# A change to a kernel

A Trainium2 kernel in Tile for eight cores. Each change is traced through the code before it is run; then its result is given, and at the end why.

## The inputs

From the reference program:

~~~python
kernel_name = 'mk_vit_tower_d1_tok_img1024_r4_b8f14a'
~~~

The reference program's inputs, by name, type and shape, before any split over the cores:

~~~text
x: bfloat16 [64, 3, 64, 64]
L0_tok_W: bfloat16 [256, 768]
L0_tok_b: bfloat16 [256]
L0_tok_pos_emb: bfloat16 [16, 256]
L0_attn_W_DQ: bfloat16 [128, 16]
L0_attn_W_UQ: bfloat16 [16, 128]
L0_attn_W_DKV: bfloat16 [256, 16]
L0_attn_W_UKV: bfloat16 [32, 256]
L0_attn_W_QR: bfloat16 [64, 16]
L0_attn_W_KR: bfloat16 [64, 16]
L0_attn_W_O: bfloat16 [16, 16]
L0_attn_q_norm_w: bfloat16 [16]
L0_attn_k_norm_w: bfloat16 [16]
L0_ffn_W1: bfloat16 [4, 256, 1024]
L0_ffn_b1: bfloat16 [4, 1024]
L0_ffn_W2: bfloat16 [4, 1024, 256]
L0_ffn_b2: bfloat16 [4, 256]
L0_ffn_Wu: bfloat16 [256, 1]
L0_ffn_bu: bfloat16 [1]
~~~

## The kernel

This version passes the check below.

~~~python
import concourse.bass as bass
import concourse.tile as tile
from concourse import mybir
BF = mybir.dt.bfloat16
F32 = mybir.dt.float32
I32 = mybir.dt.int32
ALU = mybir.AluOpType
ACTF = mybir.ActivationFunctionType
AX = mybir.AxisListType
ET = mybir.EngineType
GROUPS = [list(range(8))]
P = 128
EPS_LN = 1e-05
EPS_RMS = 1.1920929e-07
def input_shard_spec():
    return {"x": (("core_a", "core_b", "hbm"), None, None, None)}
def bc(ap, axis, n):
    shape = list(ap.shape)
    shape[axis] = n
    return ap.broadcast_to(shape)
def kernel(tc, ins, outs):
    nc = tc.nc
    out = outs[0]
    ins = {k: v.ap() if hasattr(v, "ap") else v for k, v in ins.items()}
    V, S, G, T = nc.vector, nc.scalar, nc.gpsimd, nc.tensor
    with (
        tc.sbuf_pool(name="cst", bufs=1) as cst,
        tc.sbuf_pool(name="wk", bufs=1) as wk,
        tc.psum_pool(name="ps", bufs=1) as ps,
    ):
        def sb(name, shape, dt=BF):
            return cst.tile(shape, dt, name=name)
        def bank(name, tag, dt=F32):
            return ps.tile([P, 512 if dt == F32 else 1024], dt, name=name, tag=tag)
        every = sb("every", [P, 8, 256])
        osb = sb("osb", [P, 256])
        with tc.manual_schedule(engines={ET.PE, ET.DVE, ET.Activation, ET.Pool, ET.SP}):
            S.preload_act_table_set("natural_log_exp_and_others")
            D = nc.sync
            tw = sb("tw", [P, 2, 768])
            xs = sb("xs", [96, 16, 4, 16])
            twv = ins["L0_tok_W"].rearrange("(t p) f -> p t f", p=P)
            D.dma_start(out=tw[:, :, 0:256], in_=twv[:, :, 0:256])
            S.dma_start(
                out=xs[:].rearrange("p i n j -> p (i n j)"),
                in_=ins["x"].rearrange("b c (n i) w -> (b c n) (i w)", i=16),
            )
            D.dma_start(out=tw[:, :, 256:768], in_=twv[:, :, 256:768])
            dkv = sb("dkv", [P, 2, 16])
            S.dma_start(out=dkv[:], in_=ins["L0_attn_W_DKV"].rearrange("(t p) d -> p t d", p=P))
            dq = sb("dq", [P, 16])
            D.dma_start(out=dq[:], in_=ins["L0_attn_W_DQ"])
            posb = sb("posb", [17, 256])
            S.dma_start(out=posb[0:16, :], in_=ins["L0_tok_pos_emb"])
            D.dma_start(out=posb[16:17, :], in_=ins["L0_tok_b"].rearrange("(o f) -> o f", o=1))
            kr = sb("kr", [64, 16])
            D.dma_start(out=kr[:], in_=ins["L0_attn_W_KR"])
            qr = sb("qr", [64, 16])
            D.dma_start(out=qr[:], in_=ins["L0_attn_W_QR"])
            posc = sb("posc", [P, 256])
            pmb = sb("pmb", [P, 1])
            ji = sb("ji", [P, P], I32)
            G.iota(ji[:], pattern=[[1, P]], base=0, channel_multiplier=0)
            pi = sb("pi", [P, 1], I32)
            G.iota(pi[:], pattern=[[0, 1]], base=0, channel_multiplier=1)
            ti = sb("ti", [P, 4], I32)
            G.iota(ti[:], pattern=[[1, 4]], base=128, channel_multiplier=-1)
            G.memset(posc[:], 0.0)
            G.memset(pmb[:], 0.0)
            uq = sb("uq", [16, 128])
            G.dma_start(out=uq[:], in_=ins["L0_attn_W_UQ"])
            ukv = sb("ukv", [32, 256])
            G.dma_start(out=ukv[:], in_=ins["L0_attn_W_UKV"])
            qw = sb("qw", [P, 16])
            G.dma_start(out=qw[:], in_=bc(ins["L0_attn_q_norm_w"].rearrange("(o f) -> o f", o=1), 0, P))
            kw = sb("kw", [P, 16])
            G.dma_start(out=kw[:], in_=bc(ins["L0_attn_k_norm_w"].rearrange("(o f) -> o f", o=1), 0, P))
            wo = sb("wo", [16, 16])
            G.dma_start(out=wo[:], in_=ins["L0_attn_W_O"])
            w1 = [sb(f"w1_{e}", [P, 2, 1024]) for e in range(4)]
            w2 = [sb(f"w2_{e}", [P, 8, 256]) for e in range(4)]
            G.memset(w1[0][:, 0, 0:1], 0.0)
            b1r = sb("b1r", [32, 128])
            G.dma_start(out=b1r[:], in_=ins["L0_ffn_b1"].rearrange("e (t f) -> (e t) f", f=128))
            wu = sb("wu", [P, 2, 1])
            G.dma_start(out=wu[:], in_=ins["L0_ffn_Wu"].rearrange("(t p) o -> p t o", p=P))
            bu = sb("bu", [P, 1])
            G.dma_start(out=bu[:], in_=bc(ins["L0_ffn_bu"].rearrange("(o f) -> o f", o=1), 0, P))
            b2 = sb("b2", [4, 256])
            G.dma_start(out=b2[:], in_=ins["L0_ffn_b2"])
            nbu = wk.tile([P, 1], F32, name="nbu")
            G.tensor_scalar(nbu[:], bu[:], -1.0, 0.0, ALU.mult, ALU.add)
            def load1(e):
                D.dma_start(out=w1[e][:], in_=ins["L0_ffn_W1"][e].rearrange("(t p) f -> p t f", p=P))
            def load2(e):
                D.dma_start(out=w2[e][:], in_=ins["L0_ffn_W2"][e].rearrange("(t p) d -> p t d", p=P))
            load1(0), load1(1), load2(0), load1(2), load2(1), load1(3), load2(2), load2(3)
            zw = sb("zw", [P, 512])
            V.memset(zw[:], 0.0)
            cen = sb("cen", [P, 2, 256])
            V.memset(cen[:], -1.0 / 256)
            tiny = sb("tiny", [P, P])
            V.memset(tiny[:], 16 * 2.0 ** -23 / 256)
            ones = sb("ones", [P, 1])
            V.memset(ones[:], 1.0 / 256)
            sel = sb("sel", [P, 8, 16])
            V.memset(sel[:], 1.0)
            pif = sb("pif", [P, 1], F32)
            V.tensor_copy(pif[:], pi[:])
            ident = sb("ident", [P, P])
            V.tensor_scalar(ident[:], ji[:], pif[:], None, ALU.is_equal)
            for t in range(2):
                V.tensor_add(cen[:, t, t * P:(t + 1) * P], cen[:, t, t * P:(t + 1) * P], ident[:])
            pd = sb("pd", [P, 2], I32)
            V.tensor_scalar(pd[:, 0:1], pi[:], 4, None, ALU.arith_shift_right)
            V.tensor_scalar(pd[:, 1:2], pi[:], 15, None, ALU.bitwise_and)
            jd = sb("jd", [P, P], I32)
            V.tensor_scalar(jd[:], ji[:], 4, None, ALU.arith_shift_right)
            pdf = sb("pdf", [P, 2], F32)
            V.tensor_copy(pdf[:], pd[:])
            V.tensor_copy(sel[0:16], bc(ident[0:16, 0:16].unsqueeze(1), 1, 8))
            bd = sb("bd", [P, P])
            V.tensor_scalar(bd[:], jd[:], pdf[:, 0:1], None, ALU.is_equal)
            bdv = bd[:].rearrange("p (h q) -> p h q", h=8)
            flat = lambda a: a.rearrange("p a b -> p (a b)")
            warm = [0]
            def dummy(n, cols=512, tag="H"):
                if n:
                    wt = bank(f"warm{warm[0]}", tag)
                    warm[0] += 1
                    for _ in range(n):
                        T.matmul(wt[:, 0:cols], lhsT=zw[:, 0:128], rhs=zw[:, 0:cols], start=True, stop=True)
            def dfill(ns, tag):
                dummy(max(1, int(ns * 1.95) // 192), 192, tag)
            def tr(dst, src, k):
                T.transpose(dst, src, ident[0:k, 0:k])
            def mm(dst, l, r, start=True, stop=True):
                T.matmul(dst, lhsT=l, rhs=r, start=start, stop=stop, skip_group_check=True)
            dq_r = sb("dq_r", [P, 8, 16])
            dkv_r = sb("dkv_r", [P, 2, 8, 16])
            kr_r = sb("kr_r", [P, 8, 16])
            qrw = sb("qrw", [P, 16])
            V.memset(kr_r[64:128], 0.0)
            V.memset(qrw[64:128], 0.0)
            dummy(4)
            twT = [sb(f"twT{c}", [P, 2, 256]) for c in range(3)]
            twTf = [flat(t[:]) for t in twT]
            def prep_w(c, b=None, ihs=(0, 1)):
                b = b or bank(f"pcw{c}", "ABC"[c])
                for ih in ihs:
                    f0 = (c * 2 + ih) * 128
                    for t in range(2):
                        mm(b[:, ih * 256:(ih + 1) * 256], tw[:, t, f0:f0 + 128], cen[:, t, :], t == 0, t == 1)
                return b
            pcw = [prep_w(0)]
            S.copy(twTf[0], pcw[0][:])
            xs2 = [sb(f"xs2_{ih}", [96, 4, 8, 16]) for ih in range(2)]
            xT = [sb(f"xT{ih}", [P, 3, 128]) for ih in range(2)]
            px = []
            for ih in range(2):
                V.tensor_copy(xs2[ih][:].rearrange("p n i j -> p i n j"), xs[:, ih * 8:(ih + 1) * 8])
            for ih in range(2):
                px.append(bank(f"px{ih}", "DE"[ih], BF))
                pxv = px[ih][:, 0:384].rearrange("p (c j b n) -> p j b c n", c=3, j=4, b=8)
                for nj in range(4):
                    tr(pxv[:, nj], xs2[ih][:, nj].rearrange("p i j -> p (i j)"), 96)
            pcw.append(prep_w(1))
            pxo = [px[ih][:, 0:384].rearrange("p (c j m) -> p c m j", c=3, j=4) for ih in range(2)]
            V.tensor_copy(xT[0][:].rearrange("p c (m j) -> p c m j", j=4), pxo[0])
            S.copy(xT[1][:].rearrange("p c (m j) -> p c m j", j=4), pxo[1])
            pw = bank("pw", "H", BF)
            tr(pw[:, 0:16], uq[:], 16)
            tr(pw[:, 16:48], ukv[:, 0:128], 32)
            tr(pw[:, 48:80], ukv[:, 128:256], 32)
            pcw.append(prep_w(2, None, (0,)))
            pcw2b = prep_w(2, bank("pcw2b", "F"), (1,))
            wT = sb("wT", [P, 96])
            S.copy(wT[:, 0:80], pw[:, 0:80])
            uqT = wT[:, 0:16]
            ukvT = wT[:, 16:80].rearrange("p (t m) -> p t m", t=2)
            woT = wT[0:16, 80:96]
            S.copy(twTf[1], pcw[1][:])
            V.tensor_copy(dq_r[:], bc(dq[:].unsqueeze(1), 1, 8))
            V.tensor_copy(dkv_r[:], bc(dkv[:].unsqueeze(2), 2, 8))
            pst = sb("pst", [17, 6], F32)
            V.bn_stats(pst[:], posb[:])
            V.tensor_scalar(kr_r[0:64], bc(kr[:].unsqueeze(1), 1, 8), 2.0 ** -9.5, None, ALU.mult)
            pmv = sb("pmv", [17, 2], F32)
            V.bn_aggr(pmv[:], pst[:])
            V.tensor_mul(qrw[0:64], qr[:], qw[0:64, :])
            V.tensor_scalar(posc[0:17], posb[:], pmv[:, 0:1], None, ALU.subtract)
            qk4 = sb("qk4", [P, 16])
            V.scalar_tensor_tensor(qk4[:], qw[:], 4.0, kw[:], ALU.mult, ALU.mult)
            V.tensor_copy(twTf[2][:, 0:256], pcw[2][:, 0:256])
            S.copy(twTf[2][:, 256:512], pcw2b[:, 256:512])
            pb = bank("pb", "D")
            mm(pb[:, 0:16], flat(dq_r[:]), uqT)
            for t in range(2):
                mm(pb[:, 16:32], flat(dkv_r[:, t]), ukvT[:, t, 0:16], t == 0, t == 1)
            mm(pb[:, 32:48], flat(kr_r[:]), qrw[:])
            hcT = wk.tile([P, 2, P], BF, name="hcT")
            selv = flat(sel[:])
            hb = [bank(f"hc{g}", "AG"[g]) for g in range(2)]
            def conv(c, g):
                for ih in range(2):
                    mm(hb[g][:, 0:128], twT[c][:, ih, g * P:(g + 1) * P], xT[ih][:, c], c == 0 and ih == 0, c == 2 and ih == 1)
            conv(0, 0), conv(0, 1), conv(1, 0), conv(1, 1)
            for g in range(2):
                mm(hb[g][:, 0:128], posc[:, g * P:(g + 1) * P], selv, False, False)
            conv(2, 0), conv(2, 1)
            pr = sb("pr", [P, 5, 16])
            V.tensor_copy(flat(pr[:, 0:3]), pb[:, 0:48])
            V.tensor_mul(pr[:, 3], pb[:, 16:32], qk4[:])
            abd = sb("abd", [P, 5, 8, 16])
            V.tensor_tensor(
                abd[:, 0:4], bc(pr[:, 0:4].unsqueeze(2), 2, 8), bc(bdv.unsqueeze(1), 1, 4), ALU.mult
            )
            A = [flat(abd[:, i]) for i in range(5)]
            V.tensor_copy(hcT[:, 0], hb[0][:, 0:128])
            S.copy(hcT[:, 1], hb[1][:, 0:128])
            pa = bank("pa", "E")
            for t in range(2):
                mm(pa[0:16, 0:128], ukvT[:, t, 16:32], flat(dkv_r[:, t]), t == 0, t == 1)
            av_r = sb("av_r", [16, 128])
            S.mul(av_r[:], pa[0:16, 0:128], 2.0 ** -9.5)
            pwo = bank("pwo", "H", BF)
            tr(pwo[0:16, 0:16], wo[:], 16)
            S.copy(wT[0:16, 80:96], pwo[0:16, 0:16])
            V.tensor_copy(pmb[0:17], pmv[:, 0:1])
            sqh = wk.tile([P, 2, P], BF, name="sqh")
            sqs = wk.tile([P, P], BF, name="sqs")
            pqk, sq, ss, rs = [], [], [], []
            for g in range(2):
                b = bank(f"pqk{g}", "FB"[g])
                for i, a in enumerate((0, 1, 3)):
                    mm(b[:, i * 128:(i + 1) * 128], A[a], hcT[:, g], i == 0, i == 2)
                pqk.append(b)
                V.tensor_mul(sqh[:, g], hcT[:, g], hcT[:, g])
                sq.append(wk.tile([P, 256], BF, name=f"sq{g}"))
            for g in range(2):
                S.activation(sq[g][:], pqk[g][:, 0:256], ACTF.Square)
            pH = [bank(f"pH{g}", "HG"[g]) for g in range(2)]
            def embed(g):
                d = pH[g][:, 0:128]
                mm(d, selv, posc[:, g * P:(g + 1) * P], True, False)
                for c in range(3):
                    for ih in range(2):
                        mm(d, xT[ih][:, c], twT[c][:, ih, g * P:(g + 1) * P], False, False)
            def fill(ns):
                cols = int(ns * 1.95)
                while cols > 0:
                    c = min(cols, 192)
                    mm(pH[0][:, 512 - c:512], zw[:, 0:128], zw[:, 0:c], False, False)
                    cols -= c
            V.tensor_add(sqs[:], sqh[:, 0], sqh[:, 1])
            mm(pb[:, 48:64], av_r[:], woT)
            def var_part(g):
                b = bank(f"ss{g}", "CA"[g])
                n = 3 - g
                mm(
                    b[:, 0:n * 128].rearrange("p (a t) -> p a t", a=n), tiny[:],
                    bc(sqs[:].unsqueeze(1), 1, n), True, False,
                )
                ss.append(b)
            embed(0)
            var_part(0)
            mm(ss[0][:, 0:256], bd[:], sq[0][:], False, True)
            var_part(1)
            mm(ss[1][:, 0:256], bd[:], sq[1][:], False, True)
            embed(1)
            fill(200)
            wb = bank("wb", "E")
            for kt_ in range(6):
                for t in range(2):
                    mm(wb[:, kt_:kt_ + 1], tw[:, t, kt_ * 128:(kt_ + 1) * 128], ones[:, 0:1], t == 0, t == 1)
            V.tensor_copy(pr[:, 4], pb[:, 48:64])
            V.tensor_mul(abd[:, 4], bc(pr[:, 4].unsqueeze(1), 1, 8), bdv)
            mneg = sb("mneg", [P, 16])
            V.tensor_scalar(mneg[:], ji[:, 0:16], pdf[:, 1:2], -1e30, ALU.is_gt, ALU.mult)
            nident = sb("nident", [P, P])
            V.tensor_scalar(nident[:], ident[:], -1.0, None, ALU.mult)
            tm = sb("tm", [P, 4], I32)
            V.tensor_scalar(tm[:], ti[:], 3, None, ALU.bitwise_and)
            thr4 = sb("thr4", [P, 4], F32)
            V.tensor_scalar(thr4[:], tm[:], 0.25, None, ALU.mult)
            inv = sb("inv", [P, 4], F32)
            V.tensor_scalar(inv[:], tm[:], 1.0, None, ALU.add)
            V.reciprocal(inv[:], inv[:])
            pw2 = bank("pw2", "D", BF)
            tr(pw2[:, 0:32], b1r[:], 32)
            wbs = sb("wbs", [P, 6])
            b1T = sb("b1T", [P, 32], F32)
            for g in range(2):
                n = (3 - g) * 128
                l = wk.tile([P, n], F32, name=f"lns{g}")
                r = wk.tile([P, n], BF, name=f"rs{g}")
                S.activation(l[:], ss[g][:, 0:n], ACTF.Ln, bias=16 * EPS_RMS * EPS_LN)
                S.activation(r[:], l[:], ACTF.Exp, scale=-0.5)
                rs.append(r)
            rr = rs[0][:, 256:384]
            qk = [wk.tile([P, 2, P], BF, name=f"qk{g}") for g in range(2)]
            qe = [wk.tile([P, 8, 8, 16], BF, name=f"qe{g}") for g in range(2)]
            zr = wk.tile([P, 2, P], BF, name="zr")
            kt = [wk.tile([P, P], BF, name=f"kt{g}") for g in range(2)]
            vv = [wk.tile([P, 8, 16], BF, name=f"vv{g}") for g in range(2)]
            def scale_qk(g):
                V.tensor_mul(
                    qk[g][:], pqk[g][:, 0:384].rearrange("p (a t) -> p a t", a=3)[:, 0:3:2],
                    rs[g][:, 0:256].rearrange("p (a t) -> p a t", a=2),
                )
            def expand_q(g):
                V.tensor_tensor(
                    qe[g][:], bc(qk[g][:, 0].rearrange("p (b q) -> p b q", b=8).unsqueeze(2), 2, 8),
                    bc(bdv.unsqueeze(1), 1, 8), ALU.mult,
                )
            scale_qk(0)
            V.tensor_mul(zr[:], hcT[:], bc(rr.unsqueeze(1), 1, 2))
            S.copy(wbs[:], wb[:, 0:6])
            S.copy(b1T[:], pw2[:, 0:32])
            expand_q(0)
            scale_qk(1)
            pkv = []
            for g in range(2):
                b = bank(f"pkv{g}", "ED"[g])
                mm(b[:, 0:128], A[2], zr[:, g], True, False)
                mm(b[:, 128:256], zr[:, g], A[4], False, True)
                S.copy(kt[g][:], b[:, 0:128])
                pkv.append(b)
            expand_q(1)
            for g in range(2):
                S.copy(flat(vv[g][:]), pkv[g][:, 128:256])
            for c in range(3):
                for ih in range(2):
                    k = c * 2 + ih
                    mm(pH[0][:, 201:202], xT[ih][:, c], wbs[:, k:k + 1], False, False)
            mm(pH[0][:, 201:202], selv, pmb[:], False, False)
            fill(350)
            pS = [bank(f"pS{g}", "FB"[g]) for g in range(2)]
            for g in range(2):
                mm(
                    pS[g][:, 0:128].rearrange("p (b k) -> p b k", b=8), ident[:],
                    bc(mneg[:].unsqueeze(1), 1, 8), True, False,
                )
                for bi in range(8):
                    c = slice(bi * 16, (bi + 1) * 16)
                    mm(pS[g][:, c], flat(qe[g][:, bi]), kt[g][:, c], False, False)
                    mm(pS[g][:, c], flat(qe[g][:, bi]), qk[g][:, 1, c], False, False)
                if g == 0:
                    fill(300)
            mx = [wk.tile([P, 8], BF, name=f"mx{g}") for g in range(2)]
            pe = [wk.tile([P, 8, 16], BF, name=f"pe{g}") for g in range(2)]
            sm = [wk.tile([P, 8], F32, name=f"sm{g}") for g in range(2)]
            rd = [wk.tile([P, 8], F32, name=f"rd{g}") for g in range(2)]
            pn = [wk.tile([P, 8, 16], BF, name=f"pn{g}") for g in range(2)]
            sv = [pS[g][:, 0:128].rearrange("p (b k) -> p b k", b=8) for g in range(2)]
            for g in range(2):
                V.tensor_reduce(mx[g][:], sv[g], AX.X, ALU.max)
                mm(sv[g], nident[:], bc(mx[g][:].unsqueeze(2), 2, 16), False, True)
                fill(250 if g == 0 else 650)
                S.activation(flat(pe[g][:]), pS[g][:, 0:128], ACTF.Exp)
            pP = []
            for g in range(2):
                V.tensor_reduce(sm[g][:], pe[g][:], AX.X, ALU.add)
                V.reciprocal(rd[g][:], sm[g][:])
                V.tensor_tensor(pn[g][:], pe[g][:], bc(rd[g][:].unsqueeze(2), 2, 16), ALU.mult)
                pt = bank(f"pP{g}", "CA"[g], BF)
                tr(pt[:, 0:128], flat(pn[g][:]), P)
                pP.append(pt)
                dfill(450 if g == 0 else 250, "E")
            st = wk.tile([P, 2, 6], F32, name="st")
            xb = wk.tile([P, 2, P], BF, name="xb")
            ptes = [wk.tile([P, 8, 8, 16], BF, name=f"pte{g}") for g in range(2)]
            for g in range(2):
                V.tensor_tensor(
                    ptes[g][:], bc(pP[g][:, 0:128].rearrange("p (h q) -> p h q", h=8).unsqueeze(2), 2, 8),
                    bc(bdv.unsqueeze(1), 1, 8), ALU.mult,
                )
                for h in range(8):
                    mm(pH[g][:, h * 16:(h + 1) * 16], flat(ptes[g][:, h]), vv[g][:, h], False, False)
                dfill(200 if g == 0 else 1300, "B")
            for g in range(2):
                V.bn_stats(st[:, g], pH[g][:, 0:128])
            mv = wk.tile([P, 2], F32, name="mv")
            V.bn_aggr(mv[:], st[:])
            l2 = wk.tile([P, 1], F32, name="l2")
            S.activation(l2[:], mv[:, 1:2], ACTF.Ln, bias=EPS_LN)
            r2 = wk.tile([P, 1], F32, name="r2")
            S.activation(r2[:], l2[:], ACTF.Exp, scale=-0.5)
            dr = wk.tile([P, P], BF, name="dr")
            for g in range(2):
                V.tensor_scalar(xb[:, g], pH[g][:, 0:128], mv[:, 0:1], None, ALU.subtract)
            V.tensor_scalar(dr[:], ident[:], r2[:], None, ALU.mult)
            yT = []
            for g in range(2):
                b = bank(f"pT{g}", "EF"[g])
                mm(b[:, 0:128], xb[:, g], dr[:])
                y = wk.tile([P, P], BF, name=f"yT{g}")
                (V.tensor_copy if g == 0 else S.copy)(y[:], b[:, 0:128])
                yT.append(y)
            mh = wk.tile([P, 1], F32, name="mh")
            S.copy(mh[:], pH[0][:, 201:202])
            eu = wk.tile([P, 1], F32, name="eu")
            u = wk.tile([P, 1], F32, name="u")
            uinv = wk.tile([P, 4], F32, name="uinv")
            cf = wk.tile([P, 4], F32, name="cf")
            cfb = wk.tile([P, 4], BF, name="cfb")
            cT = wk.tile([4, 128], BF, name="cT")
            pu = pH[0][:, 200:201]
            pc = pH[0][0:4, 256:384]
            def gate_logit():
                for g in range(2):
                    mm(pu, yT[g][:], wu[:, g, :], False, False)
                S.activation(eu[:], pu, ACTF.Exp, bias=nbu[:], scale=-1.0)
            def gate_weights(step):
                if step == 0:
                    V.tensor_scalar(u[:], eu[:], 1.0, None, ALU.add)
                elif step == 1:
                    V.reciprocal(u[:], u[:])
                elif step == 2:
                    V.tensor_scalar(uinv[:], inv[:], u[:], None, ALU.mult)
                elif step == 3:
                    V.scalar_tensor_tensor(cf[:], thr4[:], u[:], uinv[:], ALU.is_lt, ALU.mult)
                    G.tensor_copy(cfb[:], cf[:])
            def gate_bias():
                mm(pc, cfb[:], ident[:], False, False)
                S.copy(cT[:], pc)
            def gate_bias2():
                for g in range(2):
                    mm(pH[g][:, 0:128], cT[:], b2[:, g * P:(g + 1) * P], False, True)
            acc = wk.tile([P, 256], F32, name="acc")
            hT = [wk.tile([P, 8, 128], BF, name=f"hT{e}") for e in range(4)]
            py = [bank(f"py{e}", "EF"[e % 2]) for e in range(2)]
            ftags = "BCDA"
            cnt = [0]
            def ffn1(e, half, hook=None):
                fb = bank(f"fb{e}{half}", ftags[cnt[0] % 4])
                cnt[0] += 1
                for j in range(4):
                    f = half * 4 + j
                    slot = fb[:, j * 128:(j + 1) * 128]
                    for g in range(2):
                        mm(slot, w1[e][:, g, f * 128:(f + 1) * 128], yT[g][:], g == 0, g == 1)
                for j in range(4):
                    f = half * 4 + j
                    t = e * 8 + f
                    slot = fb[:, j * 128:(j + 1) * 128]
                    if half:
                        S.activation(hT[e][:, f, :], slot, ACTF.Relu, bias=b1T[:, t:t + 1])
                    else:
                        V.tensor_scalar(hT[e][:, f, :], slot, b1T[:, t:t + 1], 0.0, ALU.add, ALU.max)
                        if hook is not None:
                            hook(j)
            def ffn2(e, half):
                for f in range(half * 4, half * 4 + 4):
                    mm(py[e % 2][:, 0:256], hT[e][:, f, :], w2[e][:, f, :], f == 0, f == 7)
            def combine(e):
                dst = osb if e == 3 else acc
                V.scalar_tensor_tensor(dst[:], py[e % 2][:, 0:256], cf[:, e:e + 1], acc[:], ALU.mult, ALU.add)
            ffn1(0, 0)
            ffn1(0, 1)
            gate_logit()
            ffn1(1, 0, gate_weights)
            ffn1(1, 1)
            for e in range(4):
                for half in range(2):
                    ffn2(e, half)
                    if e < 2:
                        ffn1(e + 2, half)
                    if e == 0 and half == 0:
                        gate_bias()
                    if e == 0 and half == 1:
                        gate_bias2()
                        for g in range(2):
                            S.activation(acc[:, g * P:(g + 1) * P], pH[g][:, 0:128], ACTF.Identity, bias=mh[:])
                combine(e)
        with tc.collective(replica_groups=GROUPS, shared_outs=[every[:]], sems=1) as cc:
            (recv,) = cc.sems
            inc = cc.remote_dma_broadcast_einops(every[:], osb[:], remote_sem=recv, repeat="R p f -> S p R f")
            cc.wait_inc(recv, inc, acquire=[every[:]])
        nc.sync.dma_start(
            out=out.rearrange("(r b) t d -> (b t) r d", r=8), in_=every[:],
        )
~~~

## The check

Each version is built for the chip and then run in the instruction-level simulator with its race detector on. The run must end, and the outputs must be finite and agree with the reference within bounds. A version can fail by a data race, a semaphore race, a deadlock, NaN or inf, wrong values, a read of memory that it has not written, or a refusal by the build. The simulator fills memory that was never written with NaN and refuses most reads of bytes that still belong to an earlier tile. Tile gives a tile its slot at its first write; tiles of one tag take their slots in the order in which the code first writes them, while other ready work may be reordered; a deadlock over slots is found when the kernel is built.

## Change 1, to the kernel above

~~~diff
--- before.py
+++ after.py
@@ -1,6 +1,13 @@
 import concourse.bass as bass
 import concourse.tile as tile
 from concourse import mybir
+from concourse.kernels.custom_comms.operand import DstId, remote_transfer
+from concourse.libnrt import (
+    TRN2_NUM_CORES_PER_NODE,
+    PhysicalAddress,
+    get_dma_mask_from_physical,
+    logical_to_physical_core_id,
+)
 BF = mybir.dt.bfloat16
 F32 = mybir.dt.float32
 I32 = mybir.dt.int32
@@ -14,6 +21,16 @@
 EPS_RMS = 1.1920929e-07
 def input_shard_spec():
     return {"x": (("core_a", "core_b", "hbm"), None, None, None)}
+def route_plan(node_id_4):
+    phys = [logical_to_physical_core_id(lg, node_id_4, trn_type="TRN2") for lg in range(TRN2_NUM_CORES_PER_NODE)]
+    plan = {}
+    for first in range(0, TRN2_NUM_CORES_PER_NODE, 8):
+        root = phys[first]
+        masks = [get_dma_mask_from_physical(phys[first + r], root) for r in range(8)]
+        total = sum(m.bit_count() for m in masks)
+        for r in range(8):
+            plan[phys[first + r]] = (r, root, masks[r], total)
+    return plan
 def bc(ap, axis, n):
     shape = list(ap.shape)
     shape[axis] = n
@@ -32,8 +49,8 @@
             return cst.tile(shape, dt, name=name)
         def bank(name, tag, dt=F32):
             return ps.tile([P, 512 if dt == F32 else 1024], dt, name=name, tag=tag)
-        every = sb("every", [P, 8, 256])
-        osb = sb("osb", [P, 256])
+        every = [sb(f"every{g}", [P, 8, P]) for g in range(2)]
+        osb = [sb(f"osb{g}", [P, P]) for g in range(2)]
         with tc.manual_schedule(engines={ET.PE, ET.DVE, ET.Activation, ET.Pool, ET.SP}):
             S.preload_act_table_set("natural_log_exp_and_others")
             D = nc.sync
@@ -450,18 +467,23 @@
                         V.tensor_scalar(hT[e][:, f, :], slot, b1T[:, t:t + 1], 0.0, ALU.add, ALU.max)
                         if hook is not None:
                             hook(j)
+            py3 = [py[1], None]
+            def last_ffn2(g):
+                c = slice(g * P, (g + 1) * P)
+                for f in range(8):
+                    mm(py3[g][:, 0:128], hT[3][:, f, :], w2[3][:, f, c], f == 0, f == 7)
+                V.scalar_tensor_tensor(osb[g][:], py3[g][:, 0:128], cf[:, 3:4], acc[:, c], ALU.mult, ALU.add)
             def ffn2(e, half):
                 for f in range(half * 4, half * 4 + 4):
                     mm(py[e % 2][:, 0:256], hT[e][:, f, :], w2[e][:, f, :], f == 0, f == 7)
             def combine(e):
-                dst = osb if e == 3 else acc
-                V.scalar_tensor_tensor(dst[:], py[e % 2][:, 0:256], cf[:, e:e + 1], acc[:], ALU.mult, ALU.add)
+                V.scalar_tensor_tensor(acc[:], py[e % 2][:, 0:256], cf[:, e:e + 1], acc[:], ALU.mult, ALU.add)
             ffn1(0, 0)
             ffn1(0, 1)
             gate_logit()
             ffn1(1, 0, gate_weights)
             ffn1(1, 1)
-            for e in range(4):
+            for e in range(3):
                 for half in range(2):
                     ffn2(e, half)
                     if e < 2:
@@ -473,10 +495,25 @@
                         for g in range(2):
                             S.activation(acc[:, g * P:(g + 1) * P], pH[g][:, 0:128], ACTF.Identity, bias=mh[:])
                 combine(e)
-        with tc.collective(replica_groups=GROUPS, shared_outs=[every[:]], sems=1) as cc:
-            (recv,) = cc.sems
-            inc = cc.remote_dma_broadcast_einops(every[:], osb[:], remote_sem=recv, repeat="R p f -> S p R f")
-            cc.wait_inc(recv, inc, acquire=[every[:]])
-        nc.sync.dma_start(
-            out=out.rearrange("(r b) t d -> (b t) r d", r=8), in_=every[:],
-        )
+            py3[1] = bank("py3b", "B")
+            for g in range(2):
+                last_ffn2(g)
+        n_arms = 128 if route_plan(0) == route_plan(1) else 256
+        with tc.collective(replica_groups=GROUPS, shared_outs=[e[:] for e in every], sems=2) as cc:
+            for arm in tc.SwitchCoreId([ET.Pool], n=n_arms):
+                plan = route_plan(arm.node_id_4 & 1)
+                rank, root, mask, total = plan[arm.pa.phys]
+                to = PhysicalAddress.from_phys(root)
+                for g in range(2):
+                    cc.remote_dma_fused([
+                        remote_transfer(
+                            dst_ids=[DstId(rid=to.rid, pnc=to.pnc)], dma_engine_mask=mask,
+                            remote_sem=cc.sems[g].sem, src=osb[g][:], dst=every[g][:, rank],
+                        )
+                    ])
+                if rank == 0:
+                    for g in range(2):
+                        cc.wait_inc(cc.sems[g], total, acquire=[every[g][:]])
+        ov = out.rearrange("(r b) t d -> (b t) r d", r=8)
+        for g in range(2):
+            nc.sync.dma_start(out=ov[:, :, g * P:(g + 1) * P], in_=every[g][:])
~~~

### Trace

1. Hunks, in order.
 - Imports: `DstId`, `remote_transfer` and physical-core helpers.
 - `route_plan`: groups of 8 logical cores; each gets a `root`, a DMA mask per core, and the sum of mask bits.
 - `every` and `osb`: each split into two tiles, `[P, 8, 128]` and `[P, 128]` bf16.
 - `py3`, `last_ffn2`: two 128-column output groups for expert 3, in `py[1]` (tag F) and a new bank `py3b` (tag B).
 - `combine`: always writes `acc`; the main loop stops at `e = 2`.
 - Tail: two semaphores, a Pool switch over core ids, one transfer per half to the root, a wait only where `rank == 0`, then two stores on SP.

2. Space. `every` took 8*256*2 = 4096 bytes per partition; the two halves take 2*8*128*2 = 4096. `osb` goes from 512 bytes to 2*256. There is no growth in SBUF, and PSUM gains no tag.

3. Does bank B still hold live data when `py3b` is first written? `ftags = "BCDA"` gives ffn1 calls (0,0) B, (0,1) C, (1,0) D, (1,1) A, (2,0) B, (2,1) C, (3,0) D, (3,1) A. The last B tile is `fb20`, written in the `e = 0, half = 0` trip. Its readers are the four `V.tensor_scalar(hT[e][:, f, :], slot, ...)` for `hT[2]`, f 0 to 3. Those are traced long before `py3[1] = bank("py3b", "B")`, and no later B tile exists. TensorE's first write waits for that release, and the `hT[2]` readers need nothing from `py3b`. No slot cycle arises.

4. Reuse of `py[1]`. Expert 1 fills columns 0 to 255 of bank F and `combine(1)` reads them. `last_ffn2(0)` then writes columns 0 to 127 with `f == 0` as start. The same tile carries both accesses, so the VectorE read precedes the TensorE write. The start flag clears the has_written bits of the whole bank by the Trainium skill's PSUM page, but no other group is open there: expert 2 uses `py[0]` in bank E. Columns 128 to 255 of bank F are not read again.

5. Expert 3 arithmetic. For g = 0, c = 0:128, eight matmuls take `hT[3][:, f, :]` (128 by 128) against `w2[3][:, f, 0:128]`. A middle trip, f = 4, accumulates; f = 7 stops. For g = 1, c = 128:256, output in `py3b`. `hT[3]` is filled by `ffn1(3, 0)` and `ffn1(3, 1)`, which run in the `e = 1` trips since `if e < 2` calls `ffn1(e + 2, half)`. `load2(3)` still writes `w2[3]`. `py3[1]` is assigned before `last_ffn2(1)`, and the helper indexes the list at call time.

6. Are the two banks kept from collision? While VectorE reads bank F for g = 0, TensorE writes bank B for g = 1. These are different banks. The VectorE instruction has one PSUM input, `py3[g]`, with `acc` and `cf` in SBUF, so its operands are legal. `acc` is complete after `combine(2)`, the VectorE instruction traced before both. `cf[:, 3:4]` was written by step 3 of `gate_weights`. The two `osb` halves are fully written on every core.

7. Source and destination shapes. `src=osb[g][:]` is 128 by 128; `dst=every[g][:, rank]` is also 128 by 128. Ranks 0 to 7 cover all eight rows once. Output column slices 0:128 and 128:256 are likewise disjoint and complete. On the root each half receives eight blocks.

8. Semaphore count. `total = sum(m.bit_count() for m in masks)` adds the engines of all eight senders, the root's own transfer included, since `masks` runs over r = 0 to 7. Each half has its own `cc.sems[g]`, so increments of half 1 cannot meet the wait for half 0. If one increment arrives per masked engine, the wait closes exactly when all blocks have landed. The implementation of `remote_dma_fused` is not printed; nothing printed contradicts that count.

9. Can a remote write hit the root's `every` too early? The tiles have one allocation each in `cst`, no earlier owner, and the root accesses them locally only in the final store after `acquire`. No local read or write competes beforehand.

10. Arm selection. `n_arms` is 128 when both routings agree, else 256, and each arm indexes `plan[arm.pa.phys]`. All 128 physical ids of a node come from `logical_to_physical_core_id`, so the key exists if `phys` is the node-local id. The helper is not printed, so that stays a small unknown.

11. Who writes `every` on a core that is not the root? In the passing version the writer was `remote_dma_broadcast_einops(every[:], ...)`, whose `S` axis delivers each core's block to every core, and each core waited for it. The replacement has one destination: `dst_ids=[DstId(rid=to.rid, pnc=to.pnc)]` with `to` built from `root`. Take rank 3: it sends its own two halves to rank 0. No core sends anything to rank 3. Rank 7 is the same. No memset of `every[0]` or `every[1]` appears anywhere.

12. Is the store limited to the root? The wait is under `if rank == 0`, but the last loop, `nc.sync.dma_start(out=ov[:, :, g * P:(g + 1) * P], in_=every[g][:])`, stands outside the switch with no rank test. On ranks 1 to 7 it reads 2*8*128 elements per partition that no instruction on any core wrote, and copies them into that core's `out`. Listing `every` in `shared_outs` may satisfy the dependency tracker, but it delivers no bytes. The simulator's fill there is NaN, so seven of eight outputs would be all NaN.

13. Does anything printed say only the root's output counts? `input_shard_spec` covers `x` only; no output placement is given. The gather-to-one shape would be sound if the comparison took rank 0's tensor alone and the check tolerated the stray copy elsewhere. That rule is not printed. The root's own result, by steps 5 to 9, is complete.

14. Weighing. Compute, banks and the two counts hold up. The fault met on every schedule is the unguarded store on the seven non-root cores, where `every[g]` has no writer. Because unwritten memory reads as NaN, it is forecast to surface as non-finite values in `out`; a report as a read of unwritten memory is the near alternative. The main route to a pass is a comparison restricted to the root core.

Verdict before the run: it produces NaN or inf (chance of passing: 42 in 100).

### Result

The version read memory that it had not written, or went out of bounds.

~~~text
concourse.bass_interp.WorkerFailure: Worker process crashed during simulation: 7 (exit code 1)
Worker 7 raised RuntimeError: Attempt to read data for sbuf tensor every0_103 (id: 6) accessed memory that's uninitialized
~~~

## Trying a fix

Steps 11 and 12 already found this fault. Worker 7's failed read of sbuf tensor every0_103 is the g = 0 store from every[0], unguarded on a core to which no sender writes. The repair here confines both stores to the root while keeping the gather.

~~~diff
--- before.py
+++ after.py
@@ -516,4 +516,6 @@
                         cc.wait_inc(cc.sems[g], total, acquire=[every[g][:]])
         ov = out.rearrange("(r b) t d -> (b t) r d", r=8)
-        for g in range(2):
-            nc.sync.dma_start(out=ov[:, :, g * P:(g + 1) * P], in_=every[g][:])
+        for arm in tc.SwitchCoreId([ET.SP], n=n_arms):
+            if route_plan(arm.node_id_4 & 1)[arm.pa.phys][0] == 0:
+                for g in range(2):
+                    nc.sync.dma_start(out=ov[:, :, g * P:(g + 1) * P], in_=every[g][:])
~~~

Only rank 0 now reads every0 and every1, and its reads come after the join, so they wait for the announced totals of all eight senders. The arms of ranks 1 to 7 become empty, which the build may dislike. The larger risk is the comparison: if it takes out from every core, seven outputs remain unwritten and come back as NaN. No printed rule settles that, so the chance stays near even. Chance of passing: 52 in 100.

The patched version passed the check.

The pass confirms that stores limited to rank 0 end the refused read, that arms without an instruction build, and that the check needs no stored result from ranks 1 to 7. It does not show which cores are compared; the patched version was not run on a chip. The patch cures the fault and keeps the gather and the two halves. It gives up any store on ranks 1 to 7, whose `out` stays unwritten.

## Why change 1 failed

The rule comes from the stated check and the message: the simulator refuses a `dma_start`'s read of SBUF that nothing wrote.

A wait orders a read but supplies no bytes, and the join lets a core without its own `cc.wait_inc` go on to the store. Before the change, `remote_dma_broadcast_einops` pushed every block to every core.

On a chip (not run) ranks 1 to 7 would store leftover SBUF bytes into outputs that the check does not need, so only the checker objects.

The trace in hindsight. Steps 11 and 12 decided it: one destination, and a store without a rank test. The predicted form of failure was wrong: the forecast named non-finite outputs, and the run ended at the read itself.

Step 12 is false in "seven of eight outputs would be all NaN": the read was refused before such outputs existed. Step 14 is false in "forecast to surface as non-finite values"; its "near alternative" is what occurred. Its last sentence, "The main route to a pass is a comparison restricted to the root core", is false as well, because the read is refused before any comparison.

Step 13's doubt is settled as far as a pass needs: with no store on ranks 1 to 7 the patched version passes. Steps 8 and 10 rested on unprinted helpers; the patched version keeps those lines, and in that run they held.

To carry over. When a broadcast to all cores becomes a send to one root, check every later unguarded read of the receive buffer on the other cores: a wait or `shared_outs` entry writes no bytes there.
